# A change to a kernel

A Trainium2 kernel in raw Bass. Each change is traced through the code before it is run; then its result is given, and at the end why.

## The inputs

From the reference program:

~~~python
kernel_name = 'mk_early_fusion_d2_tok_img512_r4_1bf166'
~~~

The reference program's inputs, by name, type and shape:

~~~text
x: float32 [32, 3, 96, 96]
txt: float32 [32, 77, 128]
L0_tok_W_main: float32 [64, 768]
L0_tok_b_main: float32 [64]
L0_tok_W_sx: float32 [16, 768]
L0_tok_b_sx: float32 [16]
L0_tok_W_sy: float32 [16, 768]
L0_tok_b_sy: float32 [16]
L0_tok_ln_g: float32 [128]
L0_tok_ln_b: float32 [128]
L0_attn_qkv1_w: float32 [128, 384]
L0_attn_qkv2_w: float32 [128, 384]
L0_attn_proj_w: float32 [128, 128]
L0_attn_conv1_w: float32 [16, 6]
L0_attn_conv1_b: float32 [16]
L0_attn_conv2_w: float32 [4, 16]
L0_attn_conv2_b: float32 [4]
L0_attn_chain_logit: float32 []
L0_ffn_Wg: float32 [128, 8]
L0_ffn_W1: float32 [8, 128, 256]
L0_ffn_b1: float32 [8, 256]
L0_ffn_W2: float32 [8, 256, 128]
L0_ffn_b2: float32 [8, 128]
L1_attn_Wq: float32 [128, 128]
L1_attn_bq: float32 [128]
L1_attn_Wk: float32 [128, 128]
L1_attn_bk: float32 [128]
L1_attn_Wv: float32 [128, 128]
L1_attn_bv: float32 [128]
L1_attn_Wo: float32 [128, 128]
L1_attn_bo: float32 [128]
L1_attn_rel_k: float32 [137, 16]
L1_attn_rel_v: float32 [137, 16]
L1_ffn_router_w: float32 [128, 8]
L1_ffn_router_b: float32 [8]
L1_ffn_Wi: float32 [8, 128, 512]
L1_ffn_Wh: float32 [8, 128, 512]
L1_ffn_b: float32 [8, 512]
L1_ffn_Wo: float32 [8, 128, 128]
L1_ffn_bo: float32 [8, 128]
~~~

## The kernel

This version passes the check below. Parts that the changes do not touch are left out, as marked.

~~~python
from contextlib import ExitStack, contextmanager
import numpy as np
import concourse.bass as bass
from concourse import mybir
F32 = mybir.dt.float32
F16 = mybir.dt.float16
ALU = mybir.AluOpType
ACT = mybir.ActivationFunctionType
AX_X = mybir.AxisListType.X
B = 32
NT = 36
TX = 77
N = NT + TX
D = 128
H = 8
DK = D // H
# ... lines 17 to 20 left out
    def __init__(self, engine, sem, loop=0, per=0):
        self.engine, self.sem, self.base, self.per, self.n = engine, sem, loop * per, per, 0
# ... lines 23 to 37 left out
    def sb(self, name, shape, dtype=F32):
        return self.ctx.enter_context(self.nc.sbuf_tensor(f"{self.name}_{name}", shape, dtype))
# ... lines 40 to 49 left out
def after(engine, sem, count):
    if count > 0:
        engine.wait_ge(sem, count)
# ... lines 53 to 69 left out
def norm_and_turn(nc, name, h, hT, ps, ident, eps, hn=None, gate=None, gate_in=None, gate_count=0):
    M, G, BY_ACT = 8, B // 8, 6
    BY_DVE = M - BY_ACT
    with Phase(nc, name) as ph:
# ... lines 74 to 80 left out
        with ph.block() as block:
            @block.vector
            def _(dve):
                steps = Steps(dve, s["dve_step"])
                def statistics(g, which):
                    for i in which:
# ... lines 87 to 147 left out
def front(nc, h, hT, ps, ident, eps, dram, next_loads, w_chain, next_in):
    CW, M, G, PARTS = 14, 8, B // 8, 4
    COLS = M * NT
    with Phase(nc, "front") as ph:
        sb = ph.sb
# ... lines 153 to 165 left out
        with ph.block() as block:
            @block.sync
            def _(sp):
                sp.dma_start(w_x[:], dram["tok_w_x"]).then_inc(s["weights_in"], 16)
                for g in range(G):
                    rows = slice(6 * M * g, 6 * M * (g + 1))
                    sp.dma_start(xv[:, :, rows, :], dram["x_v"][:, :, rows, :]).then_inc(x_in[g], 16)
# ... lines 173 to 185 left out
            def _(pe):
                def embed(g, steps):
                    for i in steps:
                        p, c = (1, 2, 0, 3)[i // 3], i % 3
                        rows = slice(6 * M * g, 6 * M * (g + 1))
                        x_v = xv[:, c, rows, p:p + 11:2]
# ... lines 192 to 271 left out
                move_rows(G - 2)
                norm_rows(G - 1)
                move_rows(G - 1)
                act.wait_ge(s["hT_ready"], 2 * G)
            @block.vector
            def _(dve):
                tok_steps, row_steps = Steps(dve, s["tok_step"]), Steps(dve, s["row_step"])
                def tok_stats(g):
                    dve.wait_ge(s["tok_turned"], g + 1)
                    for i in range(M):
                        dve.bn_stats(tok_ln["stats"][:, M * g + i, :],
                                     ps[0:NT, 2 + 2 * (g % 2) + i // 4, i % 4 * D:(i % 4 + 1) * D]).then_inc(s["tok_stats"], 1)
                    dve.wait_ge(s["tok_stats"], M * (g + 1))
                def row_stats(g, which):
                    for i in which:
                        dve.bn_stats(row_ln["stats"][:, M * g + i, :], h[:, M * g + i, :]).then_inc(s["row_stats"], 1)
                def gains(g):
                    dve.wait_ge(s["tok_normed"], M * (g + 1))
                    x = tok[:, g % 2]
                    dve.tensor_tensor(x, x, gain[:].unsqueeze(1).broadcast_to([NT, M, D]), ALU.mult).then_inc(s["gained"], 1)
                def shifts(g):
                    dve.wait_ge(s["gained"], g + 1)
                    dve.tensor_tensor(h[0:NT, images(g), :], tok[:, g % 2], shift[:].unsqueeze(1).broadcast_to([NT, M, D]),
                                      ALU.add).then_inc(s["h_ready"], 1)
                dve.wait_ge(s["small_in"], 48)
                for g in range(G + 1):
                    if g < G:
                        tok_stats(g)
                        ln_variance(dve, tok_steps, tok_ln, images(g), s["tok_var"])
                    if g:
                        dve.wait_ge(s["h_ready"], g)
                        dve.wait_ge(txt_in[g - 1], 16)
                        row_stats(g - 1, range(0, 3))
                    if g < G:
                        dve.wait_ge(s["tok_std"], g + 1)
                        ln_scale(dve, tok_steps, tok_ln, images(g), s["tok_scale"])
                    if g:
                        row_stats(g - 1, range(3, M))
                        dve.wait_ge(s["row_stats"], M * g)
                        ln_variance(dve, row_steps, row_ln, images(g - 1), s["row_var"])
                    if g < G:
                        gains(g)
                    if g:
                        dve.wait_ge(s["row_std"], g)
                        ln_scale(dve, row_steps, row_ln, images(g - 1), s["row_scale"])
                    if g < G:
                        shifts(g)
def logic_attention(nc, h, hT, ps, ident, eps, dram):
    W = H * N
    R, G, C = 16, 7, 6
    RING, SAVED = 8, 5
    UNITS, STEPS, PAIRS = 15, 8, 4
    HALF = HB * N
    PV, FIRST = N + DK, 6
    CA, CB, GA, X, Y = 0, 2, 4, 6, 7
    SCORED = {0: ((0, 0), (0, 1)), 1: ((1, 0),), 2: ((1, 1),), 3: ((2, 0),), 4: ((2, 1),), 5: ((3, 0),), 6: ((3, 1),)}
    maps = nc.dram_tensor("la_maps", (SAVED, N, C, W), F32, kind="Internal").ap()
    with Phase(nc, "la") as ph:
        sb = ph.sb
        w_m, w_n = sb("w_m", [D, 2, 128]), sb("w_n", [D, 2, 128])
        w_v, w_out = sb("w_v", [D, 2 * D]), sb("w_out", [D, D])
        which, half_mask = sb("which", [128, 2]), sb("half_mask", [128, 2])
        key_hot, w1_rows = sb("key_hot", [128, 4]), sb("w1_rows", [128, 16])
        g_hot, w2_rows = sb("g_hot", [128, 8]), sb("w2_rows", [128, 4])
        b1, b2, w_chain = sb("b1", [128, 1]), sb("b2", [128, 1]), sb("w_chain", [N, 1])
        one, tiny = sb("one", [128, 1]), sb("tiny", [128, 1])
        w1, w2 = sb("w1", [128, 4, 16]), sb("w2", [128, 4, 4, 2])
        loads = [(w_m, "la_w_m"), (w_n, "la_w_n"), (w_v, "la_w_v"), (w_out, "la_w_out"), (which, "la_which"),
                 (half_mask, "ra_half_mask"), (key_hot, "la_key_hot"), (w1_rows, "la_w1_rows"), (g_hot, "la_g_hot"),
                 (w2_rows, "la_w2_rows"), (b1, "la_b1"), (b2, "la_b2")]
# ... lines 342 to 348 stand in the diff
        Cr, Cl = sb("Cr", [N, 3, W]), sb("Cl", [N, W])
        pairs, left = sb("pairs", [128, RING, W]), sb("left", [32, 2, W])
        hid, opened = sb("hid", [128, 4, 2, HALF]), sb("opened", [128, 2, 2, HALF])
        gate = sb("gate", [N, 4, W])
        diff, soft = sb("diff", [N, W]), sb("soft", [N, W])
        mix, ET = sb("mix", [N, 2, W]), sb("ET", [N, W])
        T, ych, yT = sb("T", [N, D]), sb("ych", [128, 4, N]), sb("yT", [128, N])
        top, total, inv = sb("top", [N, 2, H]), sb("total", [N, 2 * H]), sb("inv", [N, 2 * H])
        mix_top, mix_total, mix_inv = sb("mix_top", [N, H]), sb("mix_total", [N, H]), sb("mix_inv", [N, H])
        names = ("zeroed act_setup dve_setup qk_made qk_ready S_made half_made S_out ST_out top_ready shifted "
                 "conv_made hid_ready gate_made opened_ready PT_made PT1_out PT2_out V_made V_ready prod_made tail_made ln_ready tail_logged "
                 "T_ready chain_made ych_step ych_ready ET_made ET_ready base_made y_step yT_ready out_made added "
                 "P_raised sum_step inv_ready P_ready mix_step gates_used two_terms mix_top_step mixed E_raised E_step "
                 "E_inv E_ready diff_ready abs_ready abs_raised soft_logged soft_ready").split()
        s = {n: ph.sem(n) for n in names}
        ring = [ph.sem(f"ring{i}") for i in range(RING)]
        left_in = [ph.sem(f"left_in{i}") for i in range(2)]
        S_saved, ln_saved = ([ph.sem(f"{n}{i}") for i in range(2)] for n in ("S_saved", "ln_saved"))
        gates_in = [ph.sem(f"gates_in{i}") for i in range(2)]
        PERIODS = range(-4, B + 2)
        def ok(b):
            return 0 <= b < B
        def col(i):
            return slice(i * N, (i + 1) * N)
        def two(x):
            return x.rearrange("p (k c) -> p k c", k=2)
        def banks(bank, parts=N):
            return ps[0:parts, bank:bank + 2, 0:HALF]
        def by_head(x):
            return x.rearrange("p (h n) -> p h n", h=H)
        def per_head(x, width=N):
            return x.unsqueeze(2).broadcast_to([N, x.shape[1], width])
        def scored():
            return ps[0:N, X:X + 2, 0:HALF].rearrange("p k (s m) -> p k s m", s=4)
        def as_scored(x):
            return x.rearrange("p (s k m) -> p k s m", s=4, k=2)
        def maps_of(n, g):
            return bass.AP(maps.tensor, (n % SAVED * N + g) * C * W, [[G * C * W, R], [W, 8], [1, W]])
        with ph.block() as block:
            @block.sync
            def _(sp):
                sp.wait_ge(s["zeroed"], 1)
                def maps_in(n, g):
                    at = G * n + g
                    if at >= RING:
                        sp.wait_ge(s["conv_made"], UNITS * ((at - RING) // G) + 2 * ((at - RING) % G) + 2)
                    sp.dma_start(pairs[:, at % RING, :], maps_of(n, g)).then_inc(ring[at % RING], 16)
                def last_row_in(n):
                    after(sp, s["conv_made"], UNITS * (n - 1))
                    sp.dma_start(left[0:C, n % 2, :], maps[n % SAVED, G * R]).then_inc(left_in[n % 2], 16)
                def save(n, c, x, saved):
                    to = maps[n % SAVED, :, c:c + x.shape[1], :]
                    sp.dma_start(to[0:G * R], x[0:G * R]).then_inc(saved[n % 2], 16)
                    sp.dma_start(to[G * R:N], x[G * R:N]).then_inc(saved[n % 2], 16)
                def gates_out(c, pair):
                    sp.wait_ge(s["opened_ready"], PAIRS * c + pair + 1)
                    if pair == 0:
                        after(sp, s["gates_used"], c)
                    for i in range(2):
                        g = 2 * pair + i
                        for hf in range(2):
                            x = slice(hf * HALF, (hf + 1) * HALF)
                            if g < G:
                                sp.dma_start(gate[g:G * R:G, :, x], opened[hf:128:2, pair % 2, i, :])\
                                  .then_inc(gates_in[pair % 2], 16)
                            else:
                                sp.dma_start(gate[G * R:N, :, x], opened[hf:8:2, pair % 2, i, :])\
                                  .then_inc(gates_in[pair % 2], 16)
                for p in range(-3, B):
                    n, f, z = p + 1, p + 2, p + 3
# ... lines 419 to 428 left out
                        maps_in(n, 4)
                        maps_in(n, 5)
                    if ok(p):
                        gates_out(p, 1)
                    if ok(z):
                        sp.wait_ge(s["ST_out"], 2 * z + 2)
                        save(z, 2, ST[:], S_saved)
                    if ok(n):
                        maps_in(n, 6)
                    if ok(p):
                        gates_out(p, 2)
                    if ok(z):
                        sp.wait_ge(s["S_out"], 2 * z + 2)
                        save(z, 0, S[:, z % 4], S_saved)
                    if ok(p):
                        gates_out(p, 3)
                    if ok(f):
                        sp.wait_ge(s["ln_ready"], 2 * f + 1)
                        save(f, 4, Cr[:, f % 3:f % 3 + 1], ln_saved)
                        sp.wait_ge(s["ln_ready"], 2 * f + 2)
                        sp.wait_ge(s["tail_logged"], f + 1)
                        save(f, 5, Cl[:].unsqueeze(1), ln_saved)
            @block.gpsimd
            def _(pool):
                pool.memset(left[:], 0.0).then_inc(s["zeroed"], 1)
                for p in PERIODS:
                    m, c, f, z = p - 1, p, p + 2, p + 3
                    if ok(f):
                        pool.wait_ge(s["inv_ready"], f + 1)
                        if ok(c):
                            pool.wait_ge(s["abs_ready"], c + 1)
                        for i in range(2):
                            x = P[:, f % 2, i, :, 0:N]
                            pool.tensor_tensor(x, x, per_head(inv[:, i * H:(i + 1) * H]), ALU.mult).then_inc(s["P_ready"], 1)
                    if ok(z):
                        for i in range(2):
                            pool.wait_ge(s["top_ready"], 2 * z + i + 1)
                            if i == 0:
                                after(pool, s["tail_made"], z - 1)
                            pool.tensor_tensor(P[:, z % 2, i, :, 0:N], by_head(S[:, z % 4, i]), per_head(top[:, i]),
                                               ALU.subtract).then_inc(s["shifted"], 1)
                    if ok(m):
                        pool.wait_ge(s["E_inv"], m + 1)
                        x = by_head(mix[:, m % 2])
                        pool.tensor_tensor(x, x, per_head(mix_inv[:]), ALU.mult).then_inc(s["E_ready"], 1)
            @block.tensor
            def _(pe):
                def conv(c, g):
                    slot = (G * c + g) % RING
                    if g == G:
                        pe.wait_ge(left_in[c % 2], 16 * (c // 2 + 1))
                    else:
                        pe.wait_ge(ring[slot], 16 * ((G * c + g) // RING + 1))
                    for i in range(4 if g < G else 1):
                        u = 2 * g + i // 2
                        if i == 0 and g == 0:
                            after(pe, s["hid_ready"], UNITS * c)
                            pe.wait_ge(s["ln_ready"], 2 * min(c + 2, B))
                        elif i % 2 == 0 and g:
                            pe.wait_ge(s["hid_ready"], UNITS * c + u - 1)
                        rows = slice(32 * i, 32 * i + 32)
                        for hf in range(2):
                            x = slice(hf * HALF, (hf + 1) * HALF)
                            mm = pe.matmul(ps[64 * hf:64 * hf + 64, CA + i, 0:HALF], w1[rows].rearrange("p r o -> p (r o)"),
                                           left[:, c % 2, x] if g == G else pairs[rows, slot, x], start=True, stop=True)
                        if i % 2 or g == G:
                            mm.then_inc(s["conv_made"], 1)
                def gates(c, g):
                    if g % 2 == 0:
# ... lines 498 to 504 stand in the diff
                                       hid[:, (2 * g + i // 2) % 4, i % 2, :], start=True, stop=True)
                    mm.then_inc(s["gate_made"], 1)
                def score(z, i, part):
                    if part == 0:
                        if i == 0:
                            pe.wait_ge(s["qk_ready"], z + 1)
                            after(pe, s["ych_ready"], z - 1)
                            after(pe, s["added"], z - 5)
                        elif i < 3:
                            pe.wait_ge(s["ST_out"], 2 * z + i)
                        else:
                            pe.wait_ge(s["S_out"], 2 * z + 1)
                    else:
                        pe.wait_ge(s["half_made"], 4 * z + i + 1)
                    for t in range(2):
# ... lines 520 to 526 stand in the diff
                def turn_softmax(f, i):
                    pe.wait_ge(s["P_ready"], 2 * f + i + 1)
                    after(pe, s["ln_ready"], 2 * f)
                    for hd in range(H):
                        tr = pe.transpose(ps[0:N, (CB, CA)[i] + hd // HB, col(hd % HB)], P[:, f % 2, i, hd, 0:N], ident[0:N, 0:N])
                    tr.then_inc(s["PT_made"], 1)
                def values(f):
                    pe.wait_ge(s["S_out"], 2 * min(f + 2, B))
                    pe.matmul(ps[0:N, X, 0:2 * D], hT[:, f, :], w_v[:], start=True, stop=True).then_inc(s["V_made"], 1)
                def right_product(f):
                    pe.wait_ge(s["PT1_out"], f + 1)
                    for hd in range(H):
                        mm = pe.matmul(ps[0:N, CB + hd // HB, col(hd % HB)], PT[:, 0, col(hd)], P[:, f % 2, 1, hd, 0:N],
                                       start=True, stop=True)
                    mm.then_inc(s["prod_made"], 1)
                def left_product(f):
                    pe.wait_ge(s["PT2_out"], f + 1)
                    pe.wait_ge(s["V_ready"], f + 1)
                    for hd in range(H):
                        bank, at = (CA + hd // 3, hd % 3) if hd < FIRST else (X, hd - FIRST)
                        mm = pe.matmul(ps[0:N, bank, at * PV:(at + 1) * PV], PT[:, 1, col(hd)], P[:, f % 2, 0, hd, :],
                                       start=True, stop=True)
                        if hd == FIRST - 1:
                            mm.then_inc(s["prod_made"], 1)
                    mm.then_inc(s["tail_made"], 1)
# ... lines 552 to 558 stand in the diff
                def attend(bank, values_of, weights):
                    for t in range(2):
                        for j in range(4):
                            mm = pe.matmul(ps[32 * j:32 * j + 32, bank, col(t)], values_of[:, 32 * j:32 * j + 32],
                                           weights[:, col(2 * j + t)], start=True, stop=True)
                    return mm
                def chain(b):
                    pe.wait_ge(s["tail_logged"], b + 1)
                    attend(X, T[:], PT[:, 0]).then_inc(s["chain_made"], 1)
                def base(e):
                    pe.wait_ge(s["ET_ready"], e + 1)
                    after(pe, s["added"], e)
# ... lines 571 to 578 stand in the diff
                    mm.then_inc(s["qk_made"], 1)
                def output(e):
                    pe.wait_ge(s["yT_ready"], e + 1)
                    pe.matmul(ps[0:N, Y, 256:256 + D], yT[:], w_out[:], start=True, stop=True).then_inc(s["out_made"], 1)
                pe.wait_ge(consts_in, ALL_IN)
                pe.wait_ge(s["dve_setup"], 6)
                for p in PERIODS:
                    e, f = p - 2, p + 2
                    for g in range(STEPS):
                        if g == 0 and ok(p + 1):
                            chain(p + 1)
                        if ok(p):
                            conv(p, g)
                        if ok(p) and g:
                            gates(p, g - 1)
# ... lines 594 to 599 stand in the diff
                        turn_softmax(f, 0)
                        turn_softmax(f, 1)
                        values(f)
                        right_product(f)
                    if ok(e):
                        turn_mix(e)
                    if ok(f):
# ... lines 607 to 614 stand in the diff
            def _(act):
                def units(c, u):
                    act.wait_ge(s["conv_made"], UNITS * c + u + 1)
                    if u >= 4:
                        act.wait_ge(s["gate_made"], STEPS * c + (u - 4) // 2 + 1)
                    else:
                        after(act, s["gate_made"], STEPS * c - (1 if u < 2 else 0))
                    bank, n = (CA, CB)[u % 2], 2 if u < 2 * G else 1
                    act.activation(hid[:, u % 4, 0:n], ps[:, bank:bank + n, 0:HALF], ACT.Gelu_apprx_tanh, bias=b1[:])\
                       .then_inc(s["hid_ready"], 1)
                def open_gates(c, pair):
                    act.wait_ge(s["gate_made"], STEPS * c + 2 * pair + 2)
                    after(act, gates_in[pair % 2], 64 * ((PAIRS * c + pair) // 2))
                    act.activation(opened[:, pair % 2], ps[:, GA:GA + 2, 0:HALF], ACT.Tanh, bias=b2[:], scale=0.5)\
                       .then_inc(s["opened_ready"], 1)
                def turned_scores(z, i):
                    act.wait_ge(s["S_made"], 4 * z + i + 1)
                    if i == 0 and z >= 1:
                        act.wait_ge(S_saved[(z - 1) % 2], 64 * ((z - 1) // 2 + 1))
                    act.activation(as_scored(ST[:, i]), scored(), ACT.Copy).then_inc(s["ST_out"], 1)
                def raise_mix(m):
                    act.wait_ge(s["mixed"], m + 1)
                    act.activation(mix[:, m % 2], mix[:, m % 2], ACT.Exp, scale=0.5).then_inc(s["E_raised"], 1)
                def raise_scores(z):
                    act.wait_ge(s["shifted"], 2 * z + 2)
                    x = P[:, z % 2].rearrange("p i h n -> p (i h) n")[:, :, 0:N]
                    act.activation(x, x, ACT.Exp).then_inc(s["P_raised"], 1)
                def raise_difference(c):
                    act.wait_ge(s["abs_ready"], c + 1)
                    act.activation(soft[:], soft[:], ACT.Exp, scale=-1.0).then_inc(s["abs_raised"], 1)
                def softplus(c):
                    act.wait_ge(s["abs_raised"], c + 1)
                    act.activation(soft[:], soft[:], ACT.Ln, bias=one[0:N]).then_inc(s["soft_logged"], 1)
                def log_right(f):
                    act.wait_ge(s["prod_made"], 2 * f + 1)
                    act.activation(two(Cr[:, f % 3]), banks(CB), ACT.Ln, bias=tiny[0:N]).then_inc(s["ln_ready"], 1)
                def log_left(f):
                    act.wait_ge(s["T_ready"], 2 * f + 1)
                    if f >= 1:
                        act.wait_ge(ln_saved[(f - 1) % 2], 64 * ((f - 1) // 2 + 1))
                    x = ps[0:N, CA:CA + 2, 0:3 * PV].rearrange("p k (h n) -> p k h n", n=PV)
                    act.activation(Cl[:, 0:FIRST * N].rearrange("p (k h n) -> p k h n", k=2, n=N), x[:, :, :, 0:N],
                                   ACT.Ln, bias=tiny[0:N]).then_inc(s["ln_ready"], 1)
                    act.wait_ge(s["T_ready"], 2 * f + 2)
                    x = ps[0:N, X, 0:2 * PV].rearrange("p (h n) -> p h n", n=PV)
                    act.activation(Cl[:, FIRST * N:W].rearrange("p (h n) -> p h n", n=N), x[:, :, 0:N],
                                   ACT.Ln, bias=tiny[0:N]).then_inc(s["tail_logged"], 1)
                act.wait_ge(consts_in, ALL_IN)
                signal(act, act.activation(w_chain[:], w_chain[:], ACT.Tanh, scale=0.5), s["act_setup"], 1)
                act.wait_ge(s["dve_setup"], 6)
                for p in PERIODS:
                    m, f, z = p - 1, p + 2, p + 3
                    for u in range(UNITS):
                        if ok(p):
                            units(p, u)
                            if u in (5, 9, 13):
                                open_gates(p, (u - 5) // 4)
                        if ok(z) and u in (1, 5):
                            turned_scores(z, u // 5)
                    if ok(p):
                        open_gates(p, 3)
                    act.preload_act_table_set("natural_log_exp_and_others")
                    if ok(m):
                        raise_mix(m)
                    if ok(z):
                        raise_scores(z)
                    if ok(p):
                        raise_difference(p)
                    if ok(f):
                        log_right(f)
# ... lines 685 to 690 left out
            def _(dve):
# ... lines 692 to 697 left out
                def chained(b):
                    dve.wait_ge(s["chain_made"], b + 1)
                    y = ych[:, b % 4]
                    signal(dve, dve.tensor_scalar(y, ps[:, X, col(0)], half_mask[:, 0:1], None, ALU.mult), s["ych_step"], b + 1)
                    dve.scalar_tensor_tensor(y, ps[:, X, col(1)], half_mask[:, 1:2], y, ALU.mult, ALU.add).then_inc(s["ych_ready"], 1)
# ... lines 703 to 706 left out
                def straight_scores(z, i):
                    dve.wait_ge(s["S_made"], 4 * z + i + 3)
# ... lines 709 to 711 left out
                    signal(dve, dve.tensor_copy(as_scored(x), scored()), s["S_out"], 2 * z + i + 1)
# ... lines 713 to 721 left out
                        after(dve, s["ET_made"], m - 1)
                        done = dve.scalar_tensor_tensor(A, gate[:, 2], -0.5, gate[:, 0], ALU.mult, ALU.add)
                    elif i == 2:
                        dve.wait_ge(s["soft_ready"], m + 1)
                        done = dve.scalar_tensor_tensor(soft[:], gate[:, 1], 1.0, soft[:], ALU.add, ALU.mult)
                    elif i == 3:
                        done = dve.scalar_tensor_tensor(chain, gate[:, 3], 1.0, chain, ALU.add, ALU.mult)
                    elif i == 4:
                        dve.wait_ge(s["mix_step"], 5 * m + 3)
                        done = dve.scalar_tensor_tensor(A, A, 0.5, S2, ALU.add, ALU.mult)
                    elif i == 5:
                        dve.wait_ge(s["mix_step"], 5 * m + 4)
                        done = dve.scalar_tensor_tensor(A, S1, 2.0, A, ALU.mult, ALU.add)
                    done.then_inc(s["mix_step"], 1)
                    if i == 3:
                        dve.wait_ge(s["mix_step"], 5 * m + 3)
                        dve.sem_inc(s["gates_used"], 1)
                def mix_sum(m):
                    A = mix[:, m % 2]
                    dve.wait_ge(s["mix_step"], 5 * m + 3)
                    dve.tensor_tensor(soft[:], soft[:], Cr[:, m % 3], ALU.add).then_inc(s["two_terms"], 1)
                    dve.wait_ge(s["two_terms"], m + 1)
                    dve.wait_ge(s["mix_step"], 5 * m + 5)
                    signal(dve, dve.tensor_tensor(A, A, soft[:], ALU.add), s["mix_top_step"], 2 * m + 1)
                    dve.tensor_reduce(mix_top[:], by_head(A), AX_X, ALU.max).then_inc(s["mix_top_step"], 1)
                def mix_shift(m):
                    A = by_head(mix[:, m % 2])
                    dve.wait_ge(s["mix_top_step"], 2 * m + 2)
                    dve.tensor_tensor(A, A, per_head(mix_top[:]), ALU.subtract).then_inc(s["mixed"], 1)
                def absolute(c):
                    after(dve, s["soft_ready"], c)
                    dve.tensor_tensor(diff[:], S[:, c % 4, 1], S[:, c % 4, 0], ALU.subtract).then_inc(s["diff_ready"], 1)
                    dve.wait_ge(s["diff_ready"], c + 1)
                    dve.scalar_tensor_tensor(soft[:], diff[:], -1.0, diff[:], ALU.mult, ALU.max).then_inc(s["abs_ready"], 1)
                def turned_softmax(f):
                    dve.wait_ge(s["PT_made"], 2 * f + 1)
                    after(dve, s["chain_made"], f)
                    dve.tensor_copy(two(PT[:, 0]), banks(CB)).then_inc(s["PT1_out"], 1)
                    dve.wait_ge(s["PT_made"], 2 * f + 2)
                    dve.tensor_copy(two(PT[:, 1]), banks(CA)).then_inc(s["PT2_out"], 1)
                def values(f):
                    dve.wait_ge(s["V_made"], f + 1)
                    dve.tensor_copy(V1[:, f % 5], ps[0:N, X, 0:D])
                    after(dve, s["tail_made"], f - 1)
                    dve.tensor_copy(P[:, f % 2, 0, :, N:PV], ps[0:N, X, D:2 * D].rearrange("p (h d) -> p h d", d=DK)).then_inc(s["V_ready"], 1)
                def mix_total_of(m):
                    dve.wait_ge(s["E_raised"], m + 1)
                    signal(dve, dve.tensor_reduce(mix_total[:], by_head(mix[:, m % 2]), AX_X, ALU.add), s["E_step"], m + 1)
                    after(dve, s["E_ready"], m)
                    dve.reciprocal(mix_inv[:], mix_total[:]).then_inc(s["E_inv"], 1)
                def turned_mix(e):
                    dve.wait_ge(s["ET_made"], e + 1)
                    after(dve, s["base_made"], e)
                    dve.tensor_copy(two(ET[:]), banks(GA)).then_inc(s["ET_ready"], 1)
                def transported(f):
                    dve.wait_ge(s["prod_made"], 2 * f + 2)
                    after(dve, s["chain_made"], f)
                    dve.tensor_scalar(T[:, 0:FIRST * DK].rearrange("p (k h d) -> p k h d", k=2, d=DK),
                                      ps[0:N, CA:CA + 2, 0:3 * PV].rearrange("p k (h n) -> p k h n", n=PV)[:, :, :, N:PV],
                                      w_chain[:], None, ALU.mult).then_inc(s["T_ready"], 1)
                    dve.wait_ge(s["tail_made"], f + 1)
                    dve.tensor_scalar(T[:, FIRST * DK:D].rearrange("p (h d) -> p h d", d=DK),
                                      ps[0:N, X, 0:2 * PV].rearrange("p (h n) -> p h n", n=PV)[:, :, N:PV],
                                      w_chain[:], None, ALU.mult).then_inc(s["T_ready"], 1)
                def attended(e):
                    dve.wait_ge(s["base_made"], e + 1)
                    after(dve, s["out_made"], e)
                    dve.wait_ge(s["ych_ready"], e + 1)
                    signal(dve, dve.scalar_tensor_tensor(yT[:], ps[:, Y, col(0)], half_mask[:, 0:1], ych[:, e % 4], ALU.mult, ALU.add),
                           s["y_step"], e + 1)
# ... lines 792 to 801 stand in the diff
                def setup(i, instruction):
                    signal(dve, instruction, s["dve_setup"], i)
                setup(1, dve.memset(one[:], 1.0))
                setup(2, dve.memset(tiny[:], 1e-6))
                dve.wait_ge(consts_in, ALL_IN)
                setup(3, dve.tensor_tensor(w1[:], key_hot[:].unsqueeze(2).broadcast_to([128, 4, 16]),
                                           w1_rows[:].unsqueeze(1).broadcast_to([128, 4, 16]), ALU.mult))
                setup(4, dve.tensor_tensor(w2[:], g_hot[:].rearrange("p (r k) -> p r k", k=2).unsqueeze(2).broadcast_to([128, 4, 4, 2]),
                                           w2_rows[:].unsqueeze(1).unsqueeze(3).broadcast_to([128, 4, 4, 2]), ALU.mult))
                setup(5, dve.tensor_scalar(b2[:], b2[:], 0.5, None, ALU.mult))
                dve.wait_ge(s["act_setup"], 1)
                setup(6, dve.tensor_scalar(w_chain[:], w_chain[:], 0.5, 0.5, ALU.mult, ALU.add))
                for p in PERIODS:
                    m, c, e, f, z = p - 1, p, p - 2, p + 2, p + 3
                    if ok(p + 1):
# ... lines 817 to 822 stand in the diff
                            mixing(m, i)
                    if ok(m):
                        mix_sum(m)
                        mix_shift(m)
                    if ok(c):
                        absolute(c)
                    if ok(z):
                        straight_scores(z, 0)
                        straight_scores(z, 1)
                    if ok(f):
                        turned_softmax(f)
                        values(f)
                    if ok(m):
                        mix_total_of(m)
                    if ok(e):
                        turned_mix(e)
                    if ok(f):
# ... lines 840 to 847 stand in the diff
    E, F, TOP, PLACES = 8, 256, 2 * N // 8, 32
    HALF, Q = B // 2, 4
    GROUPS = HALF // Q
    with Phase(nc, "ec") as ph:
        sb = ph.sb
        hn = sb("hn", [N, B, D])
        w_gate = sb("w_gate", [D, E])
        w1, b1 = sb("w1", [D, E, F]), sb("b1", [128, E, 2])
        w2, b2 = sb("w2", [128, E, 2, D]), sb("b2", [128, E, D])
        place_no = sb("place_no", [N, PLACES])
        consts_in, gate_in = ph.sem("consts_in"), ph.sem("gate_in")
        with ph.block() as block:
            @block.sync
            def _(sp):
                sp.dma_start(w_gate[:], dram["ec_w_gate"]).then_inc(gate_in, 16)
                sp.dma_start(place_no[:], dram["ec_place_no"].partition_broadcast(N)).then_inc(consts_in, 16)
                sp.dma_start(b1[:], dram["ec_b1"]).then_inc(consts_in, 16)
                sp.dma_start(w1[:], dram["ec_w1"]).then_inc(consts_in, 16)
                sp.dma_start(w2[:], dram["ec_w2"]).then_inc(consts_in, 16)
                sp.dma_start(b2[:].rearrange("p e d -> p (e d)"), dram["ec_b2"].partition_broadcast(128)).then_inc(consts_in, 16)
        norm_and_turn(nc, "ec_norm", h, hT, ps, ident, eps, hn, w_gate, gate_in, 16)
        gate, place = sb("gate", [N, B, E]), sb("place", [N, B, E])
        peak, total, inv = sb("peak", [N, B]), sb("total", [N, B]), sb("inv", [N, B])
        rows = sb("rows", [128, 2, N])
        left, best = sb("left", [128, 2, N]), sb("best", [128, 2, 4, 8])
        above, equal, rank = sb("above", [128, 2, N]), sb("equal", [128, 2, N]), sb("rank", [128, 2, N])
        room, ones = sb("room", [128, 2]), sb("ones", [128, N])
        hot, weighted = sb("hot", [N, 2, E, Q, PLACES]), sb("weighted", [N, 2, E, Q, PLACES])
        chosen_x = sb("chosen_x", [D, 2, E, HALF, PLACES])
        back = sb("back", [128, 2 * GROUPS, E, N])
        hid = sb("hid", [128, 2, 2, HALF, PLACES])
        result = sb("result", [128, 2 * GROUPS, E, D])
        names = ("shifted raised gate_ready rows_made chosen turned_back place_ready hot_ready weighted_ready "
                 "gathered chosen_x_ready turned back_ready hid_zero hid_made hid_ready out_made out_ready put_back added dve_step").split()
        s = {n: ph.sem(n) for n in names}
        wide = [N, B, E]
        def images(q):
            return slice(Q * q, Q * q + Q)
        with ph.block() as block:
            @block.tensor
            def _(pe):
                def gather(q):
                    pe.wait_ge(s["hot_ready"], q + 1)
                    after(pe, s["chosen_x_ready"], q)
                    for i in range(Q):
                        mm = pe.matmul(ps[:, i // 2, i % 2 * 256:(i % 2 + 1) * 256], hn[:, Q * q + i, :], hot[:, q % 2, :, i, :],
                                       start=True, stop=True)
                    mm.then_inc(s["gathered"], 1)
                def turn(q):
                    pe.wait_ge(s["weighted_ready"], q + 1)
                    after(pe, s["back_ready"], q)
                    for e in range(E):
                        tr = pe.transpose(ps[:, 2 + e // HB, e % HB * N:(e % HB + 1) * N],
                                          weighted[:, q % 2, e].rearrange("p i s -> p (i s)"), ident[0:N, 0:N])
                    tr.then_inc(s["turned"], 1)
                def first(n):
                    k, e = n // E, n % E
                    if e == 0:
                        pe.wait_ge(s["chosen_x_ready"], GROUPS * (k + 1))
                    for c in range(2):
                        after(pe, s["hid_ready"], 2 * n - 1 + c)
                        pe.matmul(ps[:, 4 + c, 0:HALF * TOP], w1[:, e, c * 128:(c + 1) * 128], chosen_x[:, k, e, :, 0:TOP],
                                  start=True, stop=True).then_inc(s["hid_made"], 1)
                def second(n):
                    pe.wait_ge(s["hid_ready"], 2 * n + 2)
                    after(pe, s["out_ready"], n - 1)
                    for g in range(GROUPS):
                        for c in range(2):
                            mm = pe.matmul(ps[:, 6 + n % 2, g * D:(g + 1) * D], hid[:, n % 2, c, images(g)].rearrange("p i s -> p (i s)"),
                                           w2[:, n % E, c, :], start=(c == 0), stop=(c == 1))
# ... lines 918 to 979 left out
            def _(dve):
# ... lines 981 to 1016 left out
                steps.done(dve.tensor_copy(rows[:], ps[:, 1, 0:2 * N].rearrange("p (k n) -> p k n", k=2)))
                steps.done(dve.tensor_copy(left[:], rows[:]))
                for k in range(2):
# ... lines 1020 to 1024 left out
                    steps.done(dve.tensor_scalar(above[:, k, :], rows[:, k, :], last, None, ALU.is_gt))
                    steps.done(dve.tensor_scalar(equal[:, k, :], rows[:, k, :], last, None, ALU.is_equal))
# ... lines 1027 to 1054 left out
def relative_attention(nc, h, hT, ps, ident, eps, dram):
# ... lines 1056 to 1064 left out
    with Phase(nc, "ra") as ph:
        sb = ph.sb
# ... lines 1067 to 1072 left out
        rows = [(b_v, "ra_b_v"), (b_out, "ra_b_out")]
        ALL_IN = 16 * (len(loads) + len(rows))
        consts_in = ph.sem("consts_in")
        with ph.block() as block:
            @block.sync
            def _(sp):
                for tile, name in loads:
                    sp.dma_start(tile[:], dram[name]).then_inc(consts_in, 16)
                for tile, name in rows:
# ... lines 1082 to 1107 left out
        with ph.block() as block:
# ... lines 1109 to 1124 left out
            def _(pe):
                def project(c):
                    if c >= 2:
                        pe.wait_ge(s["q_ready"], c - 1)
                        pe.wait_ge(s["kv_ready"], c - 1)
                    bank, images = 3 * (c % 2), hT[:, Q4 * c:Q4 * c + Q4, :].rearrange("p b n -> p (b n)")
                    pe.matmul(ps[:, bank, 0:Q4 * N], w_q[:], images, start=True, stop=True).then_inc(s["q_made"], 1)
                    pe.matmul(ps[:, bank + 1, 0:Q4 * N], w_k[:], images, start=True, stop=True)
                    for i in range(Q4):
                        mm = pe.matmul(ps[0:N, bank + 2, i * D:(i + 1) * D], hT[:, Q4 * c + i, :], w_v[:], start=True, stop=True)
                    mm.then_inc(s["kv_made"], 1)
# ... lines 1136 to 1216 left out
                for c in range(B // Q4):
                    project(c)
# ... lines 1219 to 1365 left out
def lstm_experts(nc, h, hT, ps, ident, eps, dram, out):
    E, K, T = 8, 2, B
# ... lines 1368 to 1371 left out
    M, SPREAD = 8, (2, 4, 5, 7)
# ... lines 1373 to 1376 left out
    with Phase(nc, "ls") as ph:
        sb = ph.sb
# ... lines 1379 to 1421 left out
        with ph.block() as block:
            @block.sync
            def _(sp):
# ... lines 1425 to 1439 left out
                def weights(t):
                    k = t % 2
                    rows = slice(t * E * K, (t + 1) * E * K)
# ... lines 1443 to 1446 left out
                    sp.dma_start(w_all[:, k].rearrange("p e c -> p (e c)"),
                                 w_dram[rows, :].rearrange("r n -> (r n)").partition_broadcast(D)).then_inc(weights_in[k], 16)
                    sp.dma_start(w_row[:, k], w_dram[rows, :]).then_inc(weights_in[k], 16)
# ... lines 1450 to 1748 left out
        def sb(name, shape):
            return ctx.enter_context(nc.sbuf_tensor(name, shape, F32))
# ... lines 1751 to 1754 left out
        ps = ctx.enter_context(nc.psum_tensor("ps", [128, 8, BANK], F32))
# ... lines 1756 to 1770 left out
def host_layout(a):
# ... lines 1772 to 1804 left out
    row = np.arange(128)
    which = row % 32 // DK
    P["la_which"] = np.stack([which == i for i in range(2)], 1) * np.float32(DK ** -0.5)
# ... lines 1808 to 1858 left out
~~~

## The check

Each version is built for the chip and then run in the instruction-level simulator with its race detector on. The run must end, and the outputs must be finite and agree with the reference within bounds. A version can fail by a data race, a semaphore race, a deadlock, NaN or inf, wrong values, a read of memory that it has not written, or a refusal by the build. The simulator fills memory that was never written with NaN and refuses most reads of bytes that still belong to an earlier tile.

## Change 1, to the kernel above

~~~diff
--- before.py
+++ after.py
@@ -342,7 +342,7 @@
         ALL_IN = 16 * (len(loads) + 1)
         consts_in = ph.sem("consts_in")
         front(nc, h, hT, ps, ident, eps, dram, loads, w_chain, consts_in)
-        q, k = sb("q", [128, 2, 2 * N]), sb("k", [128, 2 * N])
+        q, k = sb("q", [128, 2, 2, 2 * N]), sb("k", [128, 2, 2 * N])
         V1 = sb("V1", [N, 5, D])
         P, PT = sb("P", [N, 2, 2, H, PV]), sb("PT", [N, 2, W])
         S, ST = sb("S", [N, 4, 2, W]), sb("ST", [N, 2, W])
@@ -498,7 +498,7 @@
                         after(pe, s["opened_ready"], PAIRS * c + g // 2)
                     if g == 0:
                         after(pe, s["ET_ready"], c - 2)
-                        after(pe, s["qk_ready"], min(c + 4, B))
+                        after(pe, s["qk_ready"], min(c + 5, B))
                     pe.wait_ge(s["hid_ready"], UNITS * c + (2 * g + 2 if g < G else UNITS))
                     for i in range(4 if g < G else 1):
                         mm = pe.matmul(ps[32 * i:32 * i + 32, GA + g % 2, 0:HALF], w2[:].rearrange("p r c k -> p (r c k)"),
@@ -520,7 +520,7 @@
                         for bank in range(2):
                             j = 2 * part + bank
                             rows = slice(32 * j, 32 * j + 32)
-                            sides = k[rows, col(t)], q[rows, i % 2, col(t)]
+                            sides = k[rows, z % 2, col(t)], q[rows, z % 2, i % 2, col(t)]
                             mm = pe.matmul(ps[0:N, X + bank, col(2 * t + part)], *(sides if i < 2 else sides[::-1]),
                                            start=True, stop=True)
                     mm.then_inc(s["S_made"] if part else s["half_made"], 1)
@@ -552,7 +552,7 @@
                 def turn_mix(e):
                     pe.wait_ge(s["E_ready"], e + 1)
                     after(pe, s["opened_ready"], PAIRS * min(e + 3, B))
-                    after(pe, s["qk_ready"], min(e + 6, B))
+                    after(pe, s["qk_ready"], min(e + 7, B))
                     for hd in range(H):
                         tr = pe.transpose(ps[0:N, GA + hd // HB, col(hd % HB)], mix[:, e % 2, col(hd)], ident[0:N, 0:N])
                     tr.then_inc(s["ET_made"], 1)
@@ -571,8 +571,8 @@
                     after(pe, s["S_out"], 2 * min(e + 6, B))
                     attend(Y, V1[:, e % 5], ET[:]).then_inc(s["base_made"], 1)
                 def project(b):
-                    after(pe, s["ET_ready"], b - 5)
-                    after(pe, s["opened_ready"], PAIRS * min(b - 3, B))
+                    after(pe, s["ET_ready"], b - 6)
+                    after(pe, s["opened_ready"], PAIRS * (b - 4))
                     for side, w in enumerate((w_n, w_m)):
                         for t in range(2):
                             mm = pe.matmul(ps[:, GA, col(2 * side + t)], w[:, t, :], hT[:, b, :], start=True, stop=True)
@@ -594,6 +594,8 @@
                         if ok(p + 3):
                             for i, part in SCORED.get(g, ()):
                                 score(p + 3, i, part)
+                        if g == 0 and ok(p + 4):
+                            project(p + 4)
                     if ok(p):
                         gates(p, 7)
                     if ok(f):
@@ -607,8 +609,6 @@
                         left_product(f)
                     if ok(e):
                         base(e)
-                    if ok(p + 4):
-                        project(p + 4)
                     if ok(e):
                         output(e)
             @block.scalar
@@ -792,10 +792,10 @@
                     dve.scalar_tensor_tensor(yT[:], ps[:, Y, col(1)], half_mask[:, 1:2], yT[:], ALU.mult, ALU.add).then_inc(s["yT_ready"], 1)
                 def projected(b):
                     dve.wait_ge(s["qk_made"], b + 1)
-                    after(dve, s["S_made"], 4 * b)
+                    after(dve, s["S_made"], 4 * (b - 1))
                     for i in range(2):
-                        dve.tensor_scalar(q[:, i], ps[:, GA, 0:2 * N], which[:, i:i + 1], None, ALU.mult)
-                    dve.tensor_copy(k[:], ps[:, GA, 2 * N:4 * N]).then_inc(s["qk_ready"], 1)
+                        dve.tensor_scalar(q[:, b % 2, i], ps[:, GA, 0:2 * N], which[:, i:i + 1], None, ALU.mult)
+                    dve.tensor_copy(k[:, b % 2], ps[:, GA, 2 * N:4 * N]).then_inc(s["qk_ready"], 1)
                 def add_output(e):
                     dve.wait_ge(s["out_made"], e + 1)
                     dve.tensor_tensor(h[:, e, :], ps[0:N, Y, 256:256 + D], h[:, e, :], ALU.add).then_inc(s["added"], 1)
@@ -817,6 +817,8 @@
                         chained(p + 1)
                     if ok(f):
                         sums(f)
+                    if ok(p + 4):
+                        projected(p + 4)
                     if ok(m):
                         softplus(m)
                         for i in range(1, 6):
@@ -840,8 +842,6 @@
                         transported(f)
                     if ok(e):
                         attended(e)
-                    if ok(p + 4):
-                        projected(p + 4)
                     if ok(e):
                         add_output(e)
 def expert_choice(nc, h, hT, ps, ident, eps, dram):
~~~

### Trace

1. Hunks in order.
 - q becomes [128, 2, 2, 2N] and k becomes [128, 2, 2N].
 - `gates` waits for `qk_ready` at c+5 instead of c+4.
 - `score` reads slot z % 2.
 - `turn_mix` waits for `qk_ready` at e+7 instead of e+6.
 - `project` waits for `ET_ready` b-6 and `opened_ready` 4(b-4).
 - On PE, `project(p + 4)` moves from the end of period p to its step g = 0, after the scores; the old call is removed.
 - `projected` waits for `S_made` 4(b-1) and writes slot b % 2.
 - On DVE, `projected(p + 4)` moves to just after `sums(f)`; the old call is removed.
 - PSUM: project uses bank GA = 4, gates and turn_mix use banks 4 and 5, and scores use banks 6 and 7.

2. Space. N = 113, W = 904, PV = 129, HALF = 452 (HB read as 4, since 8 heads fill two banks).
 - In floats: small weights and constants 1033; q 904; k 452; V1 640; P 4128; PT 1808; S 7232; ST 1808; Cr 2712; Cl 904; pairs 7232; left 1808; hid 3616; opened 1808; gate 3616; diff and soft 1808; mix 1808; ET 904; T, ych and yT 693; reductions 72.
 - The sum is 44,986 floats, or 179,944 bytes.
 - h (32·128 floats) takes 16,384 bytes, hT (32·113) 14,464 and ident 512, which gives 211,304. Rounding small tensors to 32 bytes adds about 310, for about 211,600.
 - The Trainium skill's SBUF page gives about 208 KiB = 212,992 usable, so roughly 1.3 KiB remains.
 - The declarations of the outer tensors are left out, so this is close but fits on the printed lines. The growth is 2,712 bytes. `front` is a nested phase that closes before q is allocated.

3. Slots of q and k. Does `projected(b)` overwrite a slot still being read? Slot b % 2 was last read by score(b-2), whose last part-1 increment takes `S_made` to 4(b-2)+4 = 4(b-1). That is the count awaited. For b = 0 and 1 the count is ≤ 0 and the slots are fresh. For b = 5 the wait is 16, so score(3) is finished while score(4) may read slot 0; the writes go to slot 1. For b = 31 the wait is 120, so score(29) is done. PE matmuls complete in program order, so the part-1 increment covers the part-0 reads. Closed.

4. Does the score read data already written? `pe.wait_ge(s["qk_ready"], z + 1)` at (i, part) = (0, 0) needs projected(z), which wrote slot z % 2. The increment sits on the k copy, behind both q writes in the strict-FIFO DVE queue. The operands k[rows, z % 2, col(t)] and q[rows, z % 2, i % 2, col(t)] are both [32, 113] from the same start partition. The moving and stationary roles are unchanged, so the shapes are legal.

5. Bank 4 before `project(b)`, with p = b-4. Its earlier users are:
 - turn_mix(p-3) in period p-1. The DVE copy gives `ET_ready` p-2 = b-6, which is awaited.
 - gates(p-1, ·). The last opening gives `opened_ready` 4p = 4(b-4), which is awaited. For b = 31 this is 108, covering c ≤ 26 = p-1.
 - project(b-1), read by projected(b-1). `project` holds no direct wait for that. Is it missing in the prologue, where no gates run? In period -3, PE issues score(0,0,0) first, which waits for `qk_ready` 1, then project(1). In period -2, score(1,0,0) waits for 2 before project(2). In general score(p+3,0,0) waits for `qk_ready` p+4 = b, and the new call stands after the score loop of g = 0. Only b = 0 lacks a score, and it has no predecessor. Closed by the placement.

6. Bank 4 after `project(p+4)`. The next writer in period p is gates(p, 0) at g = 1. It waits for min(p+5, 32), exactly the count after projected(p+4). At p = 28 and later the minimum is 32, the final count. gates(p, 1) uses bank 5 after it. In turn_mix(e), p = e+2 and the latest projection is e+6, so `qk_ready` e+7 is right; in periods 32 and 33 it is capped at 32. ACT reads banks 4 and 5 only after `gate_made`. No two engines meet in the bank.

7. Ordering lost by moving `projected` earlier. The score's `qk_ready` wait used to imply that DVE had finished nearly all of period p-1. Which readers of banks 6 and 7 could now be exposed?
 - transported(p+1) reads bank 6. `log_left` waits for `T_ready` 2f+2 before `tail_logged`, and chain(p+1) waits for `tail_logged` p+2, ahead of the score.
 - chained(p+1) reads bank 6. The score waits for `ych_ready` z-1 = p+2, which it produces.
 - attended(p-3) and add_output(p-3) read bank 7. The score waits for `added` z-5 = p-2, the increment of add_output(p-3).
 - At p = -1, the first period after values(0), chain(0) runs and supplies the same order. At p = -3 and -2 bank 6 has no earlier user except scores.
 - Reuse by the next z (S copies) goes through S_out and values: `values(f)` waits for `S_out` 2·min(f+2, B), which covers z = p+3.

8. Banks 0 to 3. conv(p, 0) waits for `ln_ready` 2·min(p+2, 32), whose last increment follows `T_ready` 2f+1. That order never depended on `qk_ready`. chain's T and PT reads are ordered by `tail_logged` through `T_ready`. Unaffected.

9. Deadlock, steady period p.
 - PE: chain(p+1) needs ACT's period p-1. conv(p, 0) needs ACT and loads from SP's period p-1. score(p+3, 0, 0) needs projected(p+3) from DVE's period p-1 and chained(p+1). project needs turned_mix(p-3) and open_gates(p-1, 3), both of period p-1.
 - DVE: chained(p+1) needs only chain(p+1). `sums(f)` has its body left out, but its printed name and inputs (P raised in period p-1) point backwards. Then projected(p+4) waits for `qk_made` p+5, from PE at g = 0.
 - chained precedes projected on DVE, so the score before project can pass, and project is reached without anything DVE issues later in period p.
 - gates(p, 0) then waits on projected(p+4), while DVE waits for nothing from gates before it. No cycle.

10. Does DVE waiting earlier starve another engine? mixing(p-1) and `gates_used` now follow projected(p+4). SP's gates_out(p, 0) needs `gates_used` p, but that cannot be required by PE at g = 0, whose conv(p, 0) uses loads of SP's period p-1. Pool's P_ready work in period p needs `inv_ready` from sums(f), still ahead, and `abs_ready` from absolute(p), now behind projected(p+4), but PE waits for `P_ready` only in `turn_softmax`, after project(p+4). Closed.

11. First and last trips. In period -4, project(0) has no positive after-waits and PE passed `dve_setup`. Bank 4 has no earlier user in this block. In period 27, project(31) is the last; period 28 onward skips it on both engines under the same condition ok(p + 4), so `qk_made` and `qk_ready` end at 32.

12. Semaphore races. `qk_ready`, `qk_made`, `S_made`, `ET_ready` and `opened_ready` are each incremented by one engine in order, by 1. No new wait mixes producers. Removing base→project→output on PE leaves output(e) with its own `yT_ready` wait, and add_output(e) waits for `out_made`.

13. Weighing. No fault was found. The riskiest new access is project(b) overwriting bank 4 while DVE may read projection b-1. It is closed by `pe.wait_ge(s["qk_ready"], z + 1)` in the score issued just before. The remaining doubts are the tight space total and the omitted body of `sums`. The forecast is that the version passes.

Verdict before the run: it passes the check (chance of passing: 88 in 100).

### Result

The version failed with a data race.

~~~text
PsumBankConflict: PSUM bank conflict (core 0): PE WRITE(ps) and the earlier PE WRITE(ps) both use PSUM bank 6, partitions 0-31, and nothing orders them: the earlier instruction is PE instruction #247 and engine PE is only synchronized with PE instructions through #244. PSUM collision: two Tensor Engine matmuls from different row tiles (stationary operands at SBUF partitions 64 and 0, tiling mode 32x128) write the same PSUM bank quadrant (partitions 0-112 and 0-112) without ordering. The PE array runs different row tiles of one tiling mode concurrently; on trn2 this is NRT error 1004 (PSUM_COLLISION) at 4 or more fp32 columns per matmul and silently wrong sums at 1-2 columns.
Prior Instruction I-2766 :  PE Matmult out=[dt.float32@ps_set+3411:[[4096, 113], [1, 113]]] in=[dt.float32@la_k_set+29041:[[452, 32], [1, 113]], dt.float32@la_q_set+58195:[[904, 32], [1, 113]]] start_tensor_calc=True stop_tensor_calc=True tile_size=(32, 128) tile_position=(64, 0) 
Current Instruction I-2769 :  PE Matmult wait:S[la_qk_ready]>=2 out=[dt.float32@ps_set+3072:[[4096, 113], [1, 113]]] in=[dt.float32@la_q_set+452:[[904, 32], [1, 113]], dt.float32@la_k_set+226:[[452, 32], [1, 113]]] start_tensor_calc=True stop_tensor_calc=True tile_size=(32, 128) tile_position=(0, 0) 
~~~

## Trying a fix

Offset 3411 = 6·512 + 339 is bank 6, column block 3, row tile 64, slot 0 of q and k: the last bank-6 matmul of `score(0, 3, 1)`. Offset 3072, waiting for `la_qk_ready` 2 from slot 1, is the first of `score(1, 0, 0)`, row tile 0. Before the change, `projected(1)` waited for `S_made` 4 and stood after both `straight_scores(0, ·)`, so `qk_ready` 2 ordered them. Now `after(dve, s["S_made"], 4 * (b - 1))` gives 0, and the call stands earlier. `ych_ready` and `added` ask nothing at z = 1; from z = 2, `values(z - 2)` already waits for `S_out` 2z. The repair must order the previous scores' writes and DVE copies, in banks 6 and 7. A wait for `S_out` in `score` does both and keeps two slots; restoring `S_made` 4b would not.

~~~diff
--- before.py
+++ after.py
@@ -509,4 +509,5 @@
                         if i == 0:
                             pe.wait_ge(s["qk_ready"], z + 1)
+                            after(pe, s["S_out"], 2 * z)
                             after(pe, s["ych_ready"], z - 1)
                             after(pe, s["added"], z - 5)
~~~

`S_out` 2z follows `straight_scores(z - 1, 1)`, which waits for `S_made` 4z, so both banks are written and copied out before reuse. At z = 1, DVE needs only `project(1)` and the earlier scores, all issued before the wait; later, `values` already demanded the count, so no cycle appears. Space is unchanged. The remaining risk is another ordering lost by the early `projected`, or one resting on lines left out; the printed waits seem to cover the other banks. Chance of passing: 88 in 100.

The patched version passed the check.

The run confirms that the added wait closes the reported conflict; the patched version was not run on a chip. It cures the fault: `S_out` orders both the earlier matmuls and the DVE copies. The patch keeps both slots of `q` and `k` and the early `project`. No run tested a wait for the matmuls alone. "DVE needs only `project(1)` and the earlier scores" is a guess: lines 709 to 711 of `straight_scores` are left out.

## Why change 1 failed

The rule, in the message and the Trainium skill's PSUM page, is that different row tiles of one tiling mode may not write one bank quadrant at once. A chip can be harmed: nothing stops PE running these matmuls almost back to back. The same gap also lets PE overwrite the bank while or before DVE copies it (not run separately).

The trace in hindsight. Step 7 went wrong. It listed the order lost with the early `projected`, then closed bank reuse with "`values(f)` waits for `S_out` 2·min(f+2, B), which covers z = p+3" and "At p = -3 and -2 bank 6 has no earlier user except scores". Those scores were the user at risk. The values wait was assumed present in every period, but `values(f)` stands under `if ok(f)`, false at p = -3 while `ok(z)` holds for z = 0. Listing the waits of score(1, 0, 0) with real counts would have shown that none reaches back to the end of score(0).

Step 3 correctly cleared the q and k slots, but PSUM banks 6 and 7 are not doubled. Its reliance on in-order matmul completion does not lift the row-tile rule. Step 11 tried the first trips for bank 4 only, and step 13's "No fault was found" follows from these gaps. The space sum in step 2 recounts correctly.

To carry over. When a double buffer loosens a wait or its producer moves earlier, check every single-buffered resource that wait also guarded, here the PSUM banks. Do so in the steady periods and also in the prologue, where the wait relied on instead may sit under a condition that is still false.
